# A change to a kernel

A Trainium2 kernel in raw Bass. Each change is traced through the code before it is run; then its result is given, and at the end why.

## The inputs

From the reference program:

~~~python
kernel_name = 'mk_adaln_d1_jaxref_r8_09df8c'
~~~

The reference program's inputs, by name, type and shape:

~~~text
L0_attn_x: float32 [32, 256, 128]
L0_attn_wq: float32 [128, 128]
L0_attn_wk: float32 [128, 128]
L0_attn_wv: float32 [128, 128]
L0_attn_wgq: float32 [128, 64]
L0_attn_wgk: float32 [128, 64]
L0_attn_wgv: float32 [128, 64]
L0_attn_r_out_w: float32 [64, 128]
L0_attn_gate_local_w: float32 [16, 8]
L0_attn_gate_remote_w: float32 [16, 8]
L0_attn_w_out: float32 [128, 128]
L0_ffn_gate_w1: float32 [128, 128]
L0_ffn_gate_b1: float32 [128]
L0_ffn_gate_w2: float32 [8, 128]
L0_ffn_gate_b2: float32 [8]
L0_ffn_W1: float32 [512, 128]
L0_ffn_b1: float32 [512]
L0_ffn_W2: float32 [128, 512]
L0_ffn_b2: float32 [128]
L0_ffn_TW1: float32 [8, 512, 128]
L0_ffn_Tb1: float32 [8, 512]
L0_ffn_TW2: float32 [8, 128, 512]
L0_ffn_Tb2: float32 [8, 128]
L0_c: float32 [32, 128]
L0_wmod: float32 [128, 768]
~~~

## The kernel

This version passes the check below. Parts that the changes do not touch are left out, as marked.

~~~python
from contextlib import ExitStack
import numpy as np
import concourse.bass as bass
from concourse import mybir
F32 = mybir.dt.float32
ALU = mybir.AluOpType
ACT = mybir.ActivationFunctionType
AX = mybir.AxisListType
P = 128
D = 128
H, HD = 16, 8
LH = 8
W = 32
NL = 64
E = 8
HALF = 2 * W
BIG = 1e30
def adaln_block(nc, ins, out):
    x_d = ins["L0_attn_x"]
    B, S, _ = x_d.shape
    F = ins["L0_ffn_W1"].shape[0]
    T = S // P
    NB = S // W
    BT = P // W
    POOL = S // NL
    G = H // 4
    LG = LH // 4
    J = P // E
    GB = 8
    NG = B // GB
    FC = F // P
    KW = S + W
    SCALE = float(HD) ** -0.5
    N_KBD = 16 * G
    N_VBD = 16 * 4
    with ExitStack() as ctx:
        def sb(name, shape, dt=F32):
            return ctx.enter_context(nc.sbuf_tensor(name, shape, dt))
        def sem(name):
            return ctx.enter_context(nc.semaphore(name))
        SB = [ctx.enter_context(nc.psum_tensor(f"SB{k}", [P, 512], F32)) for k in range(4)]
        WB = [ctx.enter_context(nc.psum_tensor(f"WB{k}", [P, 512], F32)) for k in range(4)]
        wq, wk = sb("wq", [P, D]), sb("wk", [P, D])
        wv = sb("wv", [P, D])
# ... lines 45 to 50 left out
        tri, tri4, w_out, wqT, wv_in, gate_cols = (early[:, k, :] for k in range(6))
        c_rows, silu_a, silu_b, silu_c, ga_sign, ga_abs = (early[0:B, k, :] for k in range(6, 12))
        gb_sign, gb_abs = early[:, 12, 0:B], early[:, 12, B:2 * B]
        PT = sb("PT", [P, G * 2 * S + 2 * P])
        wmod = PT[:, 0:6 * D]
        W1 = PT[:, 6 * D:6 * D + F].rearrange("p (c h) -> p c h", c=F // P)
        W2 = PT[:, 6 * D + F:6 * D + 2 * F]
        gate_w1, gate_w2, ga_row = (PT[0:n, 6 * D + 2 * F + k * P:6 * D + 2 * F + (k + 1) * P]
                                    for k, n in enumerate((P, E, B)))
        gate_col = sb("gate_col", [P, 2])
        gate_w1T, gate_w2T = sb("gate_w1T", [P, D]), sb("gate_w2T", [P, E])
        gate_b1, gate_b2 = sb("gate_b1", [P, 1]), sb("gate_b2", [E, 1])
        b1_col, b2_col = sb("b1_col", [P, FC]), sb("b2_col", [P, 1])
        tb1, tb2 = sb("tb1", [E, F]), sb("tb2", [E, D])
        W1T, W2T = sb("W1T", [P, F]), sb("W2T", [P, FC, D])
        TW1 = sb("TW1", [P, F // J, D])
        TW2 = sb("TW2", [P, D // J, F])
        ident = sb("ident", [P, P])
        quad = sb("quad", [P, 4])
# ... lines 70 to 72 left out
        jmask = sb("jmask", [P, J])
        gate_w = sb("gate_w", [P, 2, D])
        cur = sb("cur", [P, W])
        win = sb("win", [P, HALF])
# ... lines 77 to 79 left out
        saT, ca1T, sbT, cb1T, gbT = (sb(n, [P, B]) for n in ("saT", "ca1T", "sbT", "cb1T", "gbT"))
        GA = sb("GA", [P, B * D])
        x_all = sb("x_all", [P, B * S])
        h2T = sb("h2T", [P, B * S])
        hsum = sb("hsum", [P, B])
# ... lines 85 to 90 left out
        QT = [sb(f"QT{k}", [P, S]) for k in range(2)]
        K_ch = sb("K_ch", [P, S])
        KM = sb("KM", [P, 4, S])
        bd_scale = sb("bd_scale", [P, 4])
        KBD = sb("KBD", [P, H, KW])
        mask_rows = sb("mask_rows", [P, KW])
        GQT, GKT = sb("GQT", [P, S]), sb("GKT", [NL, NL])
        GKBD = sb("GKBD", [P, LH, NL])
        V_rows = sb("V_rows", [P, T, D])
        VBD = sb("VBD", [P, NB, 4, HD * G])
        GVBD = sb("GVBD", [P, 2, LG, W])
        mx, lmx = sb("mx", [P, 4, 8]), sb("lmx", [P, T, LH])
        PlA, PlB = sb("PlA", [P, 1, LH * W]), sb("PlB", [P, 2, LH * W])
        PL = sb("PL", [P, LG, S + P])
# ... lines 105 to 110 left out
        gT = sb("gT", [E, B])
        e_rows = sb("e_rows", [E, E, J])
        Gd = sb("Gd", [P, NG * J * GB])
        mb1T, mb2T, gmb2T = sb("mb1T", [P, FC, B]), sb("mb2T", [P, B]), sb("gmb2T", [P, B])
        mW1 = KBD[:].rearrange("p h k -> p (h k)")[:, 0:GB * F].rearrange("p (b f) -> p b f", b=GB)
        mW2 = GA[:].rearrange("p (c b h) -> p c b h", c=FC, b=GB)
# ... lines 117 to 141 left out
        (stat_d, aggr_d, eps_d, rstd_d_s, xn_d_s, x2T_done, h2T_ready, hid_done, hid_summed) = (
            sem(n) for n in ("stat_d", "aggr_d", "eps_d", "rstd_d_s", "xn_d_s", "x2T_done", "h2T_ready",
                             "hid_done", "hid_summed"))
        (g_done, g_ready, mix_done, mixed, ffn1_done, gelu_done, ffn2_done, fT_ready, fin_done, o_ready) = (
            sem(n) for n in ("g_done", "g_ready", "mix_done", "mixed", "ffn1_done", "gelu_done", "ffn2_done",
                             "fT_ready", "fin_done", "o_ready"))
        stored = [sem(f"stored{k}") for k in range(2)]
        def bc(ap, shape, *axes):
            for a in axes:
                ap = ap.unsqueeze(a)
            return ap.to_broadcast(shape)
        def at_least(eng, s, value):
            if not isinstance(value, int) or value > 0:
                eng.wait_ge(s, value)
# ... lines 156 to 162 left out
        def pipeline(eng, step, after=None):
            for it in range(4):
                step(it)
                if after is not None:
                    after(it)
            with eng.Fori(4, B) as it:
                step(it)
            for it in range(B, B + 4):
                step(it)
        def has(it, lag):
            return not isinstance(it, int) or 0 <= it - lag < B
        PT_BANKS = SB
        ga_dram = nc.dram_tensor("ga_rows", (B, D), F32, kind="Internal").ap()
        v_dram = nc.dram_tensor("v_rows", (S, 4, HD * G), F32, kind="Internal").ap()
        block = ctx.enter_context(nc.Block())
        def column(a):
            return a.rearrange("(p a) -> p a", a=1)
# ... lines 180 to 191 left out
        ] + [(b1_col[:, c:c + 1], column(ins["L0_ffn_b1"][c * P:(c + 1) * P])) for c in range(FC)] + [
            (r_out[0:NL, 0, :], ins["L0_attn_r_out_w"]), (r_out[NL:P, 1, :], ins["L0_attn_r_out_w"]),
        ]
        N_MOD, N_ATTN, N_W, N_TW = 16 * len(mod_w), 16 * len(attn_w), 16 * len(rest_w), 16 * 2 * E
        @block.sync
        def _(sp):
            def load_x(b):
                sp.dma_start(x_all[:, bass.ds(b * S, S)].rearrange("p (t d) -> p t d", t=T),
                             x_d[bass.ds(b, 1)].rearrange("b (t p) d -> p (b t) d", p=P)).then_inc(x_loaded, 16)
            def load(weights, loaded):
                for dst, src in weights:
                    sp.dma_start(dst[:] if not isinstance(dst, bass.AP) else dst, src).then_inc(loaded, 16)
            load_x(0)
            load(mod_w, mod_loaded)
            load(attn_w, attn_loaded)
            def step(it):
                if has(it, 0):
                    sp.wait_ge(x_loaded, 16 * (it + 1))
                    if not isinstance(it, int) or it + 1 < B:
                        load_x(it + 1)
                if has(it, 1):
                    sp.wait_ge(vrows_ready, it)
                    sp.dma_start(v_dram.rearrange("(t p) h n -> p t (h n)", p=P), V_rows[:]).then_inc(v_stored, 16)
                    sp.wait_ge(km_ready, it)
                    for g in range(G):
                        sp.dma_start(KBD[W * g:W * g + W, 4 * g:4 * g + 4, W:KW], KM[W * g:W * g + W]
                                     ).then_inc(kbd_loaded, 16)
                    sp.wait_ge(v_stored, 16 * it)
                    sp.wait_ge(pv_done, it)
                    for h in range(4):
                        sp.dma_start(VBD[W * h:W * h + W, :, h, :], v_dram[:, h, :].rearrange("(k c) n -> c k n", c=W)
                                     ).then_inc(vbd_loaded, 16)
            step(0)
            sp.wait_ge(zeros_ready, 1)
            load(rest_w, w_loaded)
            sp.wait_ge(zeros_ready, 2)
            sp.wait_ge(masks_ready, 1)
            for q in range(4):
                heads = slice(8, 16) if q < 2 else slice(0, 8)
                sp.dma_start(KBD[W * q:W * q + W, heads, :], bc(mask_rows[W * q:W * q + W, :], [W, 8, KW], 1)
                             ).then_inc(masks_loaded, 16)
            step(1)
            step(2)
            with sp.Fori(3, B - 1) as it:
                step(it)
            step(B - 1)
            step(B)
            with sp.Fori(0, NG) as g:
                for j in range(GB):
                    sp.wait_ge(o_ready, g * GB + (j + 1))
                    sp.dma_start(out[bass.ds(g * GB + j, 1)].rearrange("b (t p) d -> p (b t) d", p=P),
                                 o_sb[j % 2][:].rearrange("p (t d) -> p t d", t=T)).then_inc(stored[j % 2], 16)
            for k in range(2):
                sp.wait_ge(stored[k], 16 * B // 2)
        @block.gpsimd
        def _(pool):
            nc.gpsimd.memset(ident[:], 0.0).then_inc(mask_ready, 1)
            pool.wait_ge(mask_ready, 1)
            nc.gpsimd.affine_select(out=ident[:], in_=ident[:], compare_op=ALU.not_equal, fill=1.0, base=0,
                                    pattern=[[-1, P]], channel_multiplier=1).then_inc(mask_ready, 1)
            nc.gpsimd.memset(minus_half[:], -0.5).then_inc(mask_ready, 1)
            nc.gpsimd.memset(eps_row[:], 1e-5).then_inc(mask_ready, 1)
            nc.gpsimd.memset(r_out[:], 0.0).then_inc(zeros_ready, 1)
            pool.wait_ge(mask_ready, 4)
            def inv_std(b, aggr, mv, ve, eps, rstd, rstd_s):
                pool.wait_ge(aggr, T * (b + 1))
                nc.gpsimd.tensor_tensor(ve[:], mv[:, :, 1], eps_row[:], ALU.add).then_inc(eps, 1)
                pool.wait_ge(eps, b + 1)
                nc.gpsimd.tensor_tensor(rstd[:], ve[:], minus_half[:], ALU.pow).then_inc(rstd_s, 1)
            def step(it):
                if has(it, 1):
                    b = it - 1
                    pool.wait_ge(k_ready, b + 1)
                    nc.gpsimd.tensor_tensor(KM[:], bc(K_ch[:], [P, 4, S], 1), bc(bd_scale[:], [P, 4, S], 2), ALU.mult
                                            ).then_inc(km_ready, 1)
                if has(it, 0):
                    inv_std(it, aggr_a, mv_a, ve_a, eps_a, rstd_a, rstd_a_s)
                if has(it, 4):
                    inv_std(it - 4, aggr_d, mv_d, ve_d, eps_d, rstd_d, rstd_d_s)
                if has(it, 1):
                    b = it - 1
                    pool.wait_ge(gq_ready, 2 * (b + 1))
                    nc.gpsimd.tensor_tensor(GKBD[0:NL], bc(GKT[:], [NL, LH, NL], 1),
                                            bc(head[0:NL, 0:LH], [NL, LH, NL], 2), ALU.mult).then_inc(gkbd_ready, 1)
                if has(it, 3):
                    b = it - 3
                    pool.wait_ge(yga_ready, b + 1)
                    xb = x_all[:, bass.ds(b * S, S)]
                    nc.gpsimd.tensor_tensor(xb, xb, y_ga[:], ALU.add).then_inc(x1_ready, 1)
                if has(it, 2):
                    b = it - 2
                    pool.wait_ge(ag_ready, b + 1)
                    pool.wait_ge(remg_ready, b + 1)
                    at_least(pool, y_done, b)
                    nc.gpsimd.tensor_tensor(attT[:], a_gated[:], rem_g[:], ALU.add).then_inc(att_ready, 1)
            def after(it):
                if it == 0:
                    nc.gpsimd.memset(tri[:], 1.0).then_inc(mask_ready, 1)
                    pool.wait_ge(mask_ready, 5)
                    nc.gpsimd.affine_select(out=tri[:], in_=tri[:], compare_op=ALU.is_ge, fill=0.0, base=0,
                                            pattern=[[-1, P]], channel_multiplier=1).then_inc(mask_ready, 1)
                    nc.gpsimd.memset(KBD[:], 0.0).then_inc(zeros_ready, 1)
                    nc.gpsimd.memset(VBD[:], 0.0).then_inc(pv_done, 1)
                    pool.wait_ge(head_ready, 1)
                if it == 1:
                    pool.wait_ge(ga_ready, 1)
                    pool.dma_start(ga_dram, ga_row).then_inc(ga_stored, 16)
                    pool.wait_ge(ga_stored, 16)
                    pool.dma_start(GA[:], bc(ga_dram.rearrange("b d -> (b d)"), [P, B * D], 0)).then_inc(ga_loaded, 16)
                for e in (2 * it, 2 * it + 1):
                    pool.dma_start(TW1[J * e:J * e + J], ins["L0_ffn_TW1"][e].rearrange("(i j) h -> j i h", j=J)
                                   ).then_inc(tw_loaded, 16)
                    pool.dma_start(TW2[J * e:J * e + J], ins["L0_ffn_TW2"][e].rearrange("(i j) f -> j i f", j=J)
                                   ).then_inc(tw_loaded, 16)
            pipeline(pool, step, after)
        @block.scalar
        def _(act):
# ... lines 309 to 315 left out
            def step(it):
# ... lines 317 to 353 left out
                if has(it, 4):
# ... lines 355 to 359 left out
                    nc.scalar.activation(SB[1][:, 0:S], SB[1][:, 0:S], ACT.Relu, bias=gate_b1[:],
                                         accum_out=hsum[:, bass.ds(b, 1)]).then_inc(hid_summed, 1)
                if has(it, 0):
                    act.wait_ge(xT_done, it + 1)
                    at_least(act, hp_ready, it)
                    if isinstance(it, int) and it == 0:
                        act.wait_ge(mod_ready, 1)
                    nc.scalar.activation(hT[:], SB[0][:, 0:S], ACT.Identity, scale=ca1T[:, bass.ds(it, 1)],
                                         bias=saT[:, bass.ds(it, 1)]).then_inc(hT_ready, 1)
                if has(it, 1):
                    b = it - 1
# ... lines 371 to 379 left out
            def after(it):
                if it == 0:
                    act.wait_ge(wqT_done, 1)
                    nc.scalar.copy(wqT, SB[1][:, 0:D]).then_inc(wqT_ready, 1)
                    act.wait_ge(gate_w_done, 1)
                    for k in range(2):
                        nc.scalar.copy(gate_w[:, k, :].rearrange("p (h d) -> p h d", d=HD),
                                       bc(SB[2][:, k * H:(k + 1) * H], [P, H, HD], 2)).then_inc(gate_w_ready, 1)
                if it == 1:
                    act.wait_ge(wT_done, 1)
                    nc.scalar.copy(W1T[:], WB[3][:]).then_inc(wT_ready, 1)
                    act.wait_ge(wT_done, 2)
                    nc.scalar.copy(W2T[:].rearrange("p c h -> p (c h)"), WB[3][:]).then_inc(wT_ready, 1)
                    act.wait_ge(wT_done, 3)
                    nc.scalar.copy(gate_w1T[:], WB[3][:, 0:P]).then_inc(wT_ready, 1)
                    nc.scalar.copy(gate_w2T[:], WB[3][:, P:P + E]).then_inc(wT_ready, 1)
# ... lines 396 to 406 left out
        def _(dve):
            n = [0]
            chain = sem("setup_chain")
            def then(ins_):
                n[0] += 1
                ins_.then_inc(chain, 1)
                dve.wait_ge(chain, n[0])
            dve.wait_ge(silu_exp, 1)
            then(nc.vector.tensor_scalar(silu_b[:], silu_a[:], 1.0, None, ALU.add))
            then(nc.vector.reciprocal(silu_c[:], silu_b[:]))
            nc.vector.tensor_tensor(silu_b[:], silu_c[:], c_rows[:], ALU.mult).then_inc(silu_ready, 1)
            dve.wait_ge(mask_ready, 2)
            then(nc.vector.tensor_reduce(quad[:], ident[:].rearrange("p (h c) -> p h c", h=4), AX.X, ALU.add))
            then(nc.vector.tensor_reduce(head[:], ident[:].rearrange("p (h d) -> p h d", d=HD), AX.X, ALU.add))
            then(nc.vector.tensor_reduce(bd_scale[:], head[:].rearrange("p (g h) -> p h g", h=4), AX.X, ALU.add))
            then(nc.vector.tensor_scalar(bd_scale[:], bd_scale[:], SCALE, None, ALU.mult))
            nc.vector.memset(wait_carrier[:], 0.0).then_inc(head_ready, 1)
            dve.wait_ge(mod_done, 1)
            for dst, k, add in ((saT, 0, 0.0), (ca1T, 1, 1.0), (sbT, 2, 0.0), (cb1T, 3, 1.0)):
                then(nc.vector.tensor_scalar(dst[:], WB[0][:, k * B:(k + 1) * B], add, None, ALU.add))
            nc.vector.memset(wait_carrier[:], 0.0).then_inc(mod_ready, 1)
            def stats(src, st, stat, mv, aggr, b):
                for t in range(T):
                    nc.vector.bn_stats(st[:, t, :], src[:, t * D:(t + 1) * D]).then_inc(stat, 1)
# ... lines 431 to 459 left out
            def step(it):
# ... lines 461 to 467 left out
                    dve.wait_ge(rstd_a_s, it + 1)
                    at_least(dve, xT_done, it)
                    normed(x_all[:, bass.ds(it * S, S)], mv_a, rstd_a, xn_a, xn_a_s)
                if has(it, 4):
                    b = it - 4
                    dve.wait_ge(rstd_d_s, b + 1)
                    at_least(dve, x2T_done, b)
# ... lines 475 to 526 left out
                        if k < 3:
                            maximum(b, k + 1)
                        lowered(b, k)
            def after(it):
                if it == 0:
                    dve.wait_ge(attn_loaded, N_ATTN)
                    then(nc.vector.tensor_copy(wv[:].rearrange("p (h d g) -> p g h d", h=4, d=HD),
                                               wv_in[:].rearrange("p (g h d) -> p g h d", g=G, h=4)))
                    then(nc.vector.tensor_tensor(gate_cols[:, 0:2 * H].rearrange("p (k h) -> p k h", k=2), bc(head[:], [P, 2, H], 1),
                                                 bc(gate_col[:], [P, 2, H], 2), ALU.mult))
                    nc.vector.tensor_scalar(w_out_half[:], w_out[:], 0.5, None, ALU.mult).then_inc(attn_w_ready, 1)
                    for g, sign, size, dst in ((WB[2][0:B, 0:D], ga_sign, ga_abs, ga_row), (WB[2][:, P:P + B], gb_sign, gb_abs, gbT)):
                        then(nc.vector.tensor_scalar(sign[:], g, 0.0, 2.0, ALU.is_ge, ALU.mult))
                        then(nc.vector.scalar_tensor_tensor(size[:], sign[:], -1.0, g, ALU.add, ALU.mult))
                        then(nc.vector.tensor_scalar(size[:], size[:], 0.25, None, ALU.max))
                        then(nc.vector.scalar_tensor_tensor(dst[:], sign[:], -1.0, size[:], ALU.add, ALU.mult))
                    nc.vector.memset(wait_carrier[:], 0.0).then_inc(ga_ready, 1)
                    dve.wait_ge(mask_ready, 6)
                    then(nc.vector.tensor_copy(ones_bd[:].rearrange("p (h d) -> p h d", h=4), bc(quad[:], [P, 4, HD], 2)))
                    then(nc.vector.tensor_scalar(pool_bd[:], ones_bd[:], 1.0 / POOL, None, ALU.mult))
                    then(nc.vector.tensor_tensor(tri4[:].rearrange("p (k c) -> p k c", k=4), tri[:].rearrange("p (k c) -> p k c", k=4),
                                                 bc(quad[:], [P, 4, W], 2), ALU.mult))
                    then(nc.vector.tensor_reduce(cur[:], tri4[:].rearrange("p (k c) -> p c k", k=4), AX.X, ALU.add))
                    then(nc.vector.tensor_scalar(win[:, 0:W], cur[:], -BIG, None, ALU.mult))
                    then(nc.vector.tensor_scalar(win[:, W:HALF], cur[:], 1.0, BIG, ALU.subtract, ALU.mult))
                    for q in range(4):
                        rows = slice(W * q, W * q + W)
                        first = 0 if q % 2 == 0 else W
                        then(nc.vector.tensor_copy(mask_rows[rows, first:first + S].rearrange("p (k j) -> p k j", j=HALF),
                                                   bc(win[rows, :], [W, S // HALF, HALF], 1)))
                        if q % 2 == 0:
                            then(nc.vector.tensor_copy(mask_rows[rows, S:KW], win[rows, 0:W]))
                            then(nc.vector.memset(mask_rows[rows, 0:W], -BIG))
                        else:
                            then(nc.vector.tensor_copy(mask_rows[rows, 0:W], win[rows, W:HALF]))
                    for k, half in ((0, slice(64, P)), (1, slice(0, 64))):
                        then(nc.vector.tensor_copy(QT[k][half, :].rearrange("p (n j) -> p n j", j=64), bc(ident[half, half], [64, S // 64, 64], 1)))
                    then(nc.vector.tensor_copy(GQT[NL:P, :].rearrange("p (n k) -> p n k", k=POOL), bc(ident[NL:P, NL:P], [NL, NL, POOL], 2)))
                    then(nc.vector.tensor_scalar(GKBD[NL:P], bc(tri[NL:P, NL:P], [NL, LH, NL], 1), 1.0, BIG, ALU.subtract, ALU.mult))
                    then(nc.vector.tensor_copy(e_rows[:], bc(ident[0:E, 0:E], [E, E, J], 2)))
                    then(nc.vector.tensor_reduce(jmask[:], ident[:].rearrange("p (e j) -> p j e", j=J), AX.X, ALU.add))
                    nc.vector.memset(wait_carrier[:], 0.0).then_inc(masks_ready, 1)
            pipeline(dve, step, after)
            dve.wait_ge(g_done, 1)
            nc.vector.tensor_scalar(gT[:], SB[0][0:E, 0:B], 1.0 / S, gate_b2[:], ALU.mult, ALU.add).then_inc(g_ready, 1)
            dve.wait_ge(g_done, 2)
            for g in range(NG):
                nc.vector.tensor_tensor(Gd[:, g * J * GB:(g + 1) * J * GB].rearrange("p (j b) -> p j b", j=J),
                                        bc(SB[1][:, g * GB:(g + 1) * GB], [P, J, GB], 1), bc(jmask[:], [P, J, GB], 2),
                                        ALU.mult).then_inc(g_ready, 1)
            dve.wait_ge(g_done, 3)
            for c in range(FC):
                nc.vector.tensor_scalar(mb1T[:, c, :], SB[2][:, c * B:(c + 1) * B], b1_col[:, c:c + 1], None, ALU.add
                                        ).then_inc(g_ready, 1)
            then(nc.vector.tensor_scalar(mb2T[:], SB[2][:, FC * B:(FC + 1) * B], b2_col[:], None, ALU.add))
            nc.vector.tensor_tensor(gmb2T[:], mb2T[:], gbT[:], ALU.mult).then_inc(g_ready, 1)
            def mixed_rows(g, m):
                dve.wait_ge(mix_done, g * 16 + (m + 1))
                psum = (WB if m < 8 else SB)[m % 4][:].rearrange("p (r b) -> p r b", b=GB)
                if m < 8:
                    dst = mW1[:, :, m * 64:(m + 1) * 64].rearrange("p b r -> p r b")
                    base = W1T[:, m * 64:(m + 1) * 64]
                else:
                    c, half = divmod(m - 8, 2)
                    dst = mW2[:, c, :, half * 64:half * 64 + 64].rearrange("p b r -> p r b")
                    base = W2T[:, c, half * 64:half * 64 + 64]
                nc.vector.tensor_tensor(dst, psum, bc(base, [P, 64, GB], 2), ALU.add).then_inc(mixed, 1)
            def out_row(g, j):
                dve.wait_ge(fin_done, g * GB + (j + 1))
                if j >= 2:
                    dve.wait_ge(stored[j % 2], g * (16 * GB // 2) + 16 * (j // 2))
                nc.vector.tensor_tensor(o_sb[j % 2][:], SB[2 + j % 2][:, 0:S], x_all[:, bass.ds((g * GB + j) * S, S)],
                                        ALU.add).then_inc(o_ready, 1)
            def group(g, last):
                for m in range(8, 16):
                    mixed_rows(g, m)
                for j in range(GB):
                    dve.wait_ge(ffn2_done, g * GB + (j + 1))
                    if j >= 2:
                        dve.wait_ge(fin_done, g * GB + (j - 1))
                    nc.vector.tensor_scalar(fT[j % 2][:], SB[j % 2][:, 0:S], gbT[:, bass.ds(g * GB + j, 1)],
                                            gmb2T[:, bass.ds(g * GB + j, 1)], ALU.mult, ALU.add).then_inc(fT_ready, 1)
                    if not last and j >= GB - 2:
                        for m in range(4 * (j - GB + 2), 4 * (j - GB + 3)):
                            mixed_rows(g + 1, m)
                    if j >= 1:
                        out_row(g, j - 1)
                out_row(g, GB - 1)
                for k in range(2):
                    dve.wait_ge(stored[k], (g + 1) * (16 * GB // 2))
            dve.wait_ge(g_ready, 1 + NG + FC + 1)
            for m in range(8):
                mixed_rows(0, m)
            with dve.Fori(0, NG - 1) as g:
                group(g, False)
            group(NG - 1, True)
        @block.tensor
        def _(pe):
# ... lines 625 to 749 left out
            def step(it):
                if has(it, 1):
                    projections(it)
                if has(it, 2):
                    latent_T(it)
                    probs_T(it)
                    latent_values(it)
                if has(it, 1):
                    latent_value_rows(it)
                if has(it, 3):
                    b = it - 3
                    pe.wait_ge(att_ready, b + 1)
                    bank_free(pe, it, (1, vrows_ready, 1, 1))
                    for t in range(T):
                        last = mm(WB[3][:, t * P:(t + 1) * P], attT[:, t * P:(t + 1) * P], w_out_half[:], start=True,
                                  stop=True)
                    last.then_inc(y_done, 1)
                if has(it, 4):
                    pe.wait_ge(xn_d_s, T * (it - 4 + 1))
                    bank_free(pe, it, (2, pt_copied, 4, 1), (5, h2T_ready, 1, 1))
                    for t in range(T):
                        last = nc.tensor.transpose(SB[0][:, t * P:(t + 1) * P], xn_d[:, t, :], ident[:])
                    last.then_inc(x2T_done, 1)
                if has(it, 2):
                    values(it)
                    pe.wait_ge(remn_ready, it - 2 + 1)
                    bank_free(pe, it, (3, yga_ready, 1, 1), (1, vrows_ready, 1, 1))
                    for t in range(T):
                        last = mm(WB[3][:, t * P:(t + 1) * P], r_out[:, t, :], rem_n[:], start=True, stop=True)
                    last.then_inc(rem_done, 1)
                if has(it, 4):
                    b = it - 4
                    pe.wait_ge(h2T_ready, b + 1)
                    bank_free(pe, it, (2, pt_copied, 4, 2), (5, hid_summed, 1, 1))
                    mm(SB[1][:, 0:S], gate_w1T[:], h2T[:, bass.ds(b * S, S)], start=True, stop=True
                       ).then_inc(hid_done, 1)
                if has(it, 0):
                    pe.wait_ge(xn_a_s, T * (it + 1))
                    bank_free(pe, it, (4, h2T_ready, 1, 1), (2, pt_copied, 4, 1), (1, hT_ready, 1, 1))
                    for t in range(T):
                        last = nc.tensor.transpose(SB[0][:, t * P:(t + 1) * P], xn_a[:, t, :], ident[:])
                    last.then_inc(xT_done, 1)
                if has(it, 1):
                    latent_scores(it)
                    scores(it)
            def after(it):
                if it == 0:
                    pe.wait_ge(attn_loaded, N_ATTN)
                    nc.tensor.transpose(SB[1][:, 0:D], wq[:], ident[:]).then_inc(wqT_done, 1)
                    pe.wait_ge(wqT_ready, 1)
                    pe.wait_ge(attn_w_ready, 1)
                    mm(SB[2][:, 0:2 * H], wqT, gate_cols[:, 0:2 * H], start=True, stop=True).then_inc(gate_w_done, 1)
                if it == 1:
                    pe.wait_ge(w_loaded, N_W)
                    pe.wait_ge(vrows_ready, 1)
                    for c in range(FC):
                        last = nc.tensor.transpose(WB[3][:, c * P:(c + 1) * P], W1[:, c, :], ident[:])
                    last.then_inc(wT_done, 1)
                    pe.wait_ge(wT_ready, 1)
                    for c in range(FC):
                        last = nc.tensor.transpose(WB[3][:, c * P:(c + 1) * P], W2[:, c * P:(c + 1) * P], ident[:])
                    last.then_inc(wT_done, 1)
                    pe.wait_ge(wT_ready, 2)
                    nc.tensor.transpose(WB[3][:, 0:P], gate_w1, ident[:])
                    nc.tensor.transpose(WB[3][:, P:P + E], gate_w2, ident[0:E, 0:E]).then_inc(wT_done, 1)
            pipeline(pe, step, after)
            pe.wait_ge(hid_summed, B)
            pe.wait_ge(yga_ready, B)
            mm(SB[0][0:E, 0:B], gate_w2T[:], hsum[:], start=True, stop=True).then_inc(g_done, 1)
            pe.wait_ge(g_ready, 1)
            mm(SB[1][:, 0:B], e_rows[:].rearrange("e k j -> e (k j)"), gT[:], start=True, stop=True).then_inc(g_done, 1)
            for c in range(FC):
                mm(SB[2][:, c * B:(c + 1) * B], tb1[:, c * P:(c + 1) * P], gT[:], start=True, stop=True)
            mm(SB[2][:, FC * B:(FC + 1) * B], tb2[:], gT[:], start=True, stop=True).then_inc(g_done, 1)
            def mix(g, m):
                for k in range(4):
                    if m < 8:
                        lhsT = TW1[:, 4 * m + k, :]
                    else:
                        c, half = divmod(m - 8, 2)
                        lhsT = TW2[:, 4 * half + k, c * P:(c + 1) * P]
                    last = mm((WB if m < 8 else SB)[m % 4][:, k * P:(k + 1) * P], lhsT,
                              Gd[:, bass.ds(g * (J * GB), J * GB)], start=True, stop=True)
                last.then_inc(mix_done, 1)
            def ffn1(g, j):
                if j < 2:
                    pe.wait_ge(mixed, g * 16 + 8)
                else:
                    pe.wait_ge(gelu_done, g * (FC * GB) + FC * (j - 1))
                for c in range(FC):
                    last = mm(WB[2 * (j % 2) + c // 2][:, (c % 2) * S:(c % 2 + 1) * S], mW1[:, j, c * P:(c + 1) * P],
                              h2T[:, bass.ds((g * GB + j) * S, S)], start=True, stop=True)
                last.then_inc(ffn1_done, 1)
# ... lines 843 to 855 left out
                for t in range(T):
                    last = nc.tensor.transpose(SB[2 + j % 2][:, t * P:(t + 1) * P], fT[j % 2][:, t * P:(t + 1) * P], ident[:])
                last.then_inc(fin_done, 1)
            def group(g, last):
                for m in range(8, 16):
                    if m >= 12:
                        pe.wait_ge(mixed, g * 16 + (m - 3))
                    mix(g, m)
                for j in range(GB):
                    ffn2(g, j)
                    if j + 2 < GB:
                        ffn1(g, j + 2)
                    if not last and j == GB - 2:
                        for m in range(4):
                            if m % 2 == 0:
                                pe.wait_ge(gelu_done, g * (FC * GB) + FC * (GB - 1 + m // 2))
                            mix(g + 1, m)
                    if not last and j == GB - 1:
                        for m in range(4, 8):
                            pe.wait_ge(mixed, g * 16 + (16 + m - 3))
                            mix(g + 1, m)
                    if j >= 1:
                        final_T(g, j - 1)
                final_T(g, GB - 1)
                if not last:
                    ffn1(g + 1, 0)
                    ffn1(g + 1, 1)
                    pe.wait_ge(o_ready, (g + 1) * GB)
            pe.wait_ge(tw_loaded, N_TW)
            pe.wait_ge(g_ready, 1 + NG + FC + 1)
            for m in range(8):
                if m >= 4:
                    pe.wait_ge(mixed, m - 3)
                mix(0, m)
            ffn1(0, 0)
            ffn1(0, 1)
            with pe.Fori(0, NG - 1) as g:
                group(g, False)
            group(NG - 1, True)
_NAMES = ["L0_attn_x", "L0_attn_wq", "L0_attn_wk", "L0_attn_wv", "L0_attn_wgq", "L0_attn_wgk", "L0_attn_wgv",
# ... lines 896 to 898 left out
def kernel(**inputs):
# ... lines 900 to 902 left out
    arrays, ins = {}, {}
    for name in _NAMES:
        a = np.ascontiguousarray(inputs[name])
        arrays[f"in_{name}"] = a
        ins[name] = nc.dram_tensor(f"in_{name}", a.shape, mybir.dt.from_np(a.dtype), kind="ExternalInput").ap()
    x = arrays["in_L0_attn_x"]
    out = nc.dram_tensor("out_x", x.shape, mybir.dt.from_np(x.dtype), kind="ExternalOutput").ap()
# ... lines 910 to 913 left out
~~~

## The check

Each version is built for the chip and then run in the instruction-level simulator with its race detector on. The run must end, and the outputs must be finite and agree with the reference within bounds. A version can fail by a data race, a semaphore race, a deadlock, NaN or inf, wrong values, a read of memory that it has not written, or a refusal by the build. The simulator fills memory that was never written with NaN and refuses most reads of bytes that still belong to an earlier tile.

## Change 1, to the kernel above

~~~diff
--- before.py
+++ after.py
@@ -169,6 +169,8 @@
                 step(it)
             for it in range(B, B + 4):
                 step(it)
+                if after is not None:
+                    after(it)
         def has(it, lag):
             return not isinstance(it, int) or 0 <= it - lag < B
         PT_BANKS = SB
@@ -192,6 +194,8 @@
         ] + [(b1_col[:, c:c + 1], column(ins["L0_ffn_b1"][c * P:(c + 1) * P])) for c in range(FC)] + [
             (r_out[0:NL, 0, :], ins["L0_attn_r_out_w"]), (r_out[NL:P, 1, :], ins["L0_attn_r_out_w"]),
         ]
+        N_G0 = 1 + 1 + FC + 1
+        N_G = N_G0 + 1 + (NG - 1) + FC + 1
         N_MOD, N_ATTN, N_W, N_TW = 16 * len(mod_w), 16 * len(attn_w), 16 * len(rest_w), 16 * 2 * E
         @block.sync
         def _(sp):
@@ -252,7 +256,17 @@
             nc.gpsimd.memset(minus_half[:], -0.5).then_inc(mask_ready, 1)
             nc.gpsimd.memset(eps_row[:], 1e-5).then_inc(mask_ready, 1)
             nc.gpsimd.memset(r_out[:], 0.0).then_inc(zeros_ready, 1)
-            pool.wait_ge(mask_ready, 4)
+            nc.gpsimd.memset(tri[:], 1.0).then_inc(mask_ready, 1)
+            nc.gpsimd.memset(KBD[:], 0.0).then_inc(zeros_ready, 1)
+            pool.wait_ge(mask_ready, 5)
+            nc.gpsimd.affine_select(out=tri[:], in_=tri[:], compare_op=ALU.is_ge, fill=0.0, base=0,
+                                    pattern=[[-1, P]], channel_multiplier=1).then_inc(mask_ready, 1)
+            nc.gpsimd.memset(VBD[:], 0.0).then_inc(pv_done, 1)
+            def load_experts(e):
+                pool.dma_start(TW1[J * e:J * e + J], ins["L0_ffn_TW1"][e].rearrange("(i j) h -> j i h", j=J)
+                               ).then_inc(tw_loaded, 16)
+                pool.dma_start(TW2[J * e:J * e + J], ins["L0_ffn_TW2"][e].rearrange("(i j) f -> j i f", j=J)
+                               ).then_inc(tw_loaded, 16)
             def inv_std(b, aggr, mv, ve, eps, rstd, rstd_s):
                 pool.wait_ge(aggr, T * (b + 1))
                 nc.gpsimd.tensor_tensor(ve[:], mv[:, :, 1], eps_row[:], ALU.add).then_inc(eps, 1)
@@ -286,23 +300,15 @@
                     nc.gpsimd.tensor_tensor(attT[:], a_gated[:], rem_g[:], ALU.add).then_inc(att_ready, 1)
             def after(it):
                 if it == 0:
-                    nc.gpsimd.memset(tri[:], 1.0).then_inc(mask_ready, 1)
-                    pool.wait_ge(mask_ready, 5)
-                    nc.gpsimd.affine_select(out=tri[:], in_=tri[:], compare_op=ALU.is_ge, fill=0.0, base=0,
-                                            pattern=[[-1, P]], channel_multiplier=1).then_inc(mask_ready, 1)
-                    nc.gpsimd.memset(KBD[:], 0.0).then_inc(zeros_ready, 1)
-                    nc.gpsimd.memset(VBD[:], 0.0).then_inc(pv_done, 1)
                     pool.wait_ge(head_ready, 1)
                 if it == 1:
                     pool.wait_ge(ga_ready, 1)
                     pool.dma_start(ga_dram, ga_row).then_inc(ga_stored, 16)
                     pool.wait_ge(ga_stored, 16)
                     pool.dma_start(GA[:], bc(ga_dram.rearrange("b d -> (b d)"), [P, B * D], 0)).then_inc(ga_loaded, 16)
-                for e in (2 * it, 2 * it + 1):
-                    pool.dma_start(TW1[J * e:J * e + J], ins["L0_ffn_TW1"][e].rearrange("(i j) h -> j i h", j=J)
-                                   ).then_inc(tw_loaded, 16)
-                    pool.dma_start(TW2[J * e:J * e + J], ins["L0_ffn_TW2"][e].rearrange("(i j) f -> j i f", j=J)
-                                   ).then_inc(tw_loaded, 16)
+                if 1 <= it < 4:
+                    for e in range(E * (it - 1) // 3, E * it // 3):
+                        load_experts(e)
             pipeline(pool, step, after)
         @block.scalar
         def _(act):
@@ -363,7 +369,7 @@
                     act.wait_ge(xT_done, it + 1)
                     at_least(act, hp_ready, it)
                     if isinstance(it, int) and it == 0:
-                        act.wait_ge(mod_ready, 1)
+                        act.wait_ge(mod_ready, 4)
                     nc.scalar.activation(hT[:], SB[0][:, 0:S], ACT.Identity, scale=ca1T[:, bass.ds(it, 1)],
                                          bias=saT[:, bass.ds(it, 1)]).then_inc(hT_ready, 1)
                 if has(it, 1):
@@ -407,24 +413,26 @@
         def _(dve):
             n = [0]
             chain = sem("setup_chain")
-            def then(ins_):
+            def beside(ins_):
                 n[0] += 1
                 ins_.then_inc(chain, 1)
+            def then(ins_):
+                beside(ins_)
                 dve.wait_ge(chain, n[0])
             dve.wait_ge(silu_exp, 1)
             then(nc.vector.tensor_scalar(silu_b[:], silu_a[:], 1.0, None, ALU.add))
             then(nc.vector.reciprocal(silu_c[:], silu_b[:]))
             nc.vector.tensor_tensor(silu_b[:], silu_c[:], c_rows[:], ALU.mult).then_inc(silu_ready, 1)
             dve.wait_ge(mask_ready, 2)
-            then(nc.vector.tensor_reduce(quad[:], ident[:].rearrange("p (h c) -> p h c", h=4), AX.X, ALU.add))
+            beside(nc.vector.tensor_reduce(quad[:], ident[:].rearrange("p (h c) -> p h c", h=4), AX.X, ALU.add))
             then(nc.vector.tensor_reduce(head[:], ident[:].rearrange("p (h d) -> p h d", d=HD), AX.X, ALU.add))
             then(nc.vector.tensor_reduce(bd_scale[:], head[:].rearrange("p (g h) -> p h g", h=4), AX.X, ALU.add))
             then(nc.vector.tensor_scalar(bd_scale[:], bd_scale[:], SCALE, None, ALU.mult))
             nc.vector.memset(wait_carrier[:], 0.0).then_inc(head_ready, 1)
-            dve.wait_ge(mod_done, 1)
-            for dst, k, add in ((saT, 0, 0.0), (ca1T, 1, 1.0), (sbT, 2, 0.0), (cb1T, 3, 1.0)):
-                then(nc.vector.tensor_scalar(dst[:], WB[0][:, k * B:(k + 1) * B], add, None, ALU.add))
-            nc.vector.memset(wait_carrier[:], 0.0).then_inc(mod_ready, 1)
+            def modulation():
+                dve.wait_ge(mod_done, 1)
+                for dst, k, add in ((saT, 0, 0.0), (ca1T, 1, 1.0), (sbT, 2, 0.0), (cb1T, 3, 1.0)):
+                    nc.vector.tensor_scalar(dst[:], WB[0][:, k * B:(k + 1) * B], add, None, ALU.add).then_inc(mod_ready, 1)
             def stats(src, st, stat, mv, aggr, b):
                 for t in range(T):
                     nc.vector.bn_stats(st[:, t, :], src[:, t * D:(t + 1) * D]).then_inc(stat, 1)
@@ -468,6 +476,8 @@
                     dve.wait_ge(rstd_a_s, it + 1)
                     at_least(dve, xT_done, it)
                     normed(x_all[:, bass.ds(it * S, S)], mv_a, rstd_a, xn_a, xn_a_s)
+                    if isinstance(it, int) and it == 0:
+                        modulation()
                 if has(it, 4):
                     b = it - 4
                     dve.wait_ge(rstd_d_s, b + 1)
@@ -527,10 +537,48 @@
                         if k < 3:
                             maximum(b, k + 1)
                         lowered(b, k)
+            def mixed_rows(g, m):
+                dve.wait_ge(mix_done, g * 16 + (m + 1))
+                psum = (WB if m < 8 else SB)[m % 4][:].rearrange("p (r b) -> p r b", b=GB)
+                if m < 8:
+                    dst = mW1[:, :, m * 64:(m + 1) * 64].rearrange("p b r -> p r b")
+                    base = W1T[:, m * 64:(m + 1) * 64]
+                else:
+                    c, half = divmod(m - 8, 2)
+                    dst = mW2[:, c, :, half * 64:half * 64 + 64].rearrange("p b r -> p r b")
+                    base = W2T[:, c, half * 64:half * 64 + 64]
+                nc.vector.tensor_tensor(dst, psum, bc(base, [P, 64, GB], 2), ALU.add).then_inc(mixed, 1)
+            def experts(g0, g1, done):
+                cols = slice(g0 * GB, g1 * GB)
+                n_b = (g1 - g0) * GB
+                dve.wait_ge(g_done, done + 1)
+                nc.vector.tensor_scalar(gT[:, cols], WB[2][0:E, 0:n_b] if g0 == 0 else SB[0][0:E, 0:n_b], 1.0 / S,
+                                        gate_b2[:], ALU.mult, ALU.add).then_inc(g_ready, 1)
+                dve.wait_ge(g_done, done + 2)
+                rows, biases = (WB[2], WB[2][:, n_b:]) if g0 == 0 else (SB[1], SB[2][:])
+                for g in range(g0, g1):
+                    nc.vector.tensor_tensor(Gd[:, g * J * GB:(g + 1) * J * GB].rearrange("p (j b) -> p j b", j=J),
+                                            bc(rows[:, (g - g0) * GB:(g - g0 + 1) * GB], [P, J, GB], 1),
+                                            bc(jmask[:], [P, J, GB], 2), ALU.mult).then_inc(g_ready, 1)
+                dve.wait_ge(g_done, done + 3)
+                for c in range(FC):
+                    nc.vector.tensor_scalar(mb1T[:, c, cols], biases[:, c * n_b:(c + 1) * n_b], b1_col[:, c:c + 1], None,
+                                            ALU.add).then_inc(g_ready, 1)
+                then(nc.vector.tensor_scalar(mb2T[:, cols], biases[:, FC * n_b:(FC + 1) * n_b], b2_col[:], None, ALU.add))
+                nc.vector.tensor_tensor(gmb2T[:, cols], mb2T[:, cols], gbT[:, cols], ALU.mult).then_inc(g_ready, 1)
             def after(it):
+                if it == B + 1:
+                    experts(0, 1, 0)
+                if it == B + 2:
+                    for m in range(2):
+                        mixed_rows(0, m)
+                if it == B + 3:
+                    for m in range(2, 8):
+                        mixed_rows(0, m)
+                    experts(1, NG, 3)
                 if it == 0:
                     dve.wait_ge(attn_loaded, N_ATTN)
-                    then(nc.vector.tensor_copy(wv[:].rearrange("p (h d g) -> p g h d", h=4, d=HD),
+                    beside(nc.vector.tensor_copy(wv[:].rearrange("p (h d g) -> p g h d", h=4, d=HD),
                                                wv_in[:].rearrange("p (g h d) -> p g h d", g=G, h=4)))
                     then(nc.vector.tensor_tensor(gate_cols[:, 0:2 * H].rearrange("p (k h) -> p k h", k=2), bc(head[:], [P, 2, H], 1),
                                                  bc(gate_col[:], [P, 2, H], 2), ALU.mult))
@@ -547,50 +595,26 @@
                     then(nc.vector.tensor_tensor(tri4[:].rearrange("p (k c) -> p k c", k=4), tri[:].rearrange("p (k c) -> p k c", k=4),
                                                  bc(quad[:], [P, 4, W], 2), ALU.mult))
                     then(nc.vector.tensor_reduce(cur[:], tri4[:].rearrange("p (k c) -> p c k", k=4), AX.X, ALU.add))
-                    then(nc.vector.tensor_scalar(win[:, 0:W], cur[:], -BIG, None, ALU.mult))
+                    beside(nc.vector.tensor_scalar(win[:, 0:W], cur[:], -BIG, None, ALU.mult))
                     then(nc.vector.tensor_scalar(win[:, W:HALF], cur[:], 1.0, BIG, ALU.subtract, ALU.mult))
                     for q in range(4):
                         rows = slice(W * q, W * q + W)
                         first = 0 if q % 2 == 0 else W
-                        then(nc.vector.tensor_copy(mask_rows[rows, first:first + S].rearrange("p (k j) -> p k j", j=HALF),
+                        beside(nc.vector.tensor_copy(mask_rows[rows, first:first + S].rearrange("p (k j) -> p k j", j=HALF),
                                                    bc(win[rows, :], [W, S // HALF, HALF], 1)))
                         if q % 2 == 0:
-                            then(nc.vector.tensor_copy(mask_rows[rows, S:KW], win[rows, 0:W]))
+                            beside(nc.vector.tensor_copy(mask_rows[rows, S:KW], win[rows, 0:W]))
                             then(nc.vector.memset(mask_rows[rows, 0:W], -BIG))
                         else:
-                            then(nc.vector.tensor_copy(mask_rows[rows, 0:W], win[rows, W:HALF]))
+                            beside(nc.vector.tensor_copy(mask_rows[rows, 0:W], win[rows, W:HALF]))
                     for k, half in ((0, slice(64, P)), (1, slice(0, 64))):
-                        then(nc.vector.tensor_copy(QT[k][half, :].rearrange("p (n j) -> p n j", j=64), bc(ident[half, half], [64, S // 64, 64], 1)))
-                    then(nc.vector.tensor_copy(GQT[NL:P, :].rearrange("p (n k) -> p n k", k=POOL), bc(ident[NL:P, NL:P], [NL, NL, POOL], 2)))
-                    then(nc.vector.tensor_scalar(GKBD[NL:P], bc(tri[NL:P, NL:P], [NL, LH, NL], 1), 1.0, BIG, ALU.subtract, ALU.mult))
-                    then(nc.vector.tensor_copy(e_rows[:], bc(ident[0:E, 0:E], [E, E, J], 2)))
+                        beside(nc.vector.tensor_copy(QT[k][half, :].rearrange("p (n j) -> p n j", j=64), bc(ident[half, half], [64, S // 64, 64], 1)))
+                    beside(nc.vector.tensor_copy(GQT[NL:P, :].rearrange("p (n k) -> p n k", k=POOL), bc(ident[NL:P, NL:P], [NL, NL, POOL], 2)))
+                    beside(nc.vector.tensor_scalar(GKBD[NL:P], bc(tri[NL:P, NL:P], [NL, LH, NL], 1), 1.0, BIG, ALU.subtract, ALU.mult))
+                    beside(nc.vector.tensor_copy(e_rows[:], bc(ident[0:E, 0:E], [E, E, J], 2)))
                     then(nc.vector.tensor_reduce(jmask[:], ident[:].rearrange("p (e j) -> p j e", j=J), AX.X, ALU.add))
                     nc.vector.memset(wait_carrier[:], 0.0).then_inc(masks_ready, 1)
             pipeline(dve, step, after)
-            dve.wait_ge(g_done, 1)
-            nc.vector.tensor_scalar(gT[:], SB[0][0:E, 0:B], 1.0 / S, gate_b2[:], ALU.mult, ALU.add).then_inc(g_ready, 1)
-            dve.wait_ge(g_done, 2)
-            for g in range(NG):
-                nc.vector.tensor_tensor(Gd[:, g * J * GB:(g + 1) * J * GB].rearrange("p (j b) -> p j b", j=J),
-                                        bc(SB[1][:, g * GB:(g + 1) * GB], [P, J, GB], 1), bc(jmask[:], [P, J, GB], 2),
-                                        ALU.mult).then_inc(g_ready, 1)
-            dve.wait_ge(g_done, 3)
-            for c in range(FC):
-                nc.vector.tensor_scalar(mb1T[:, c, :], SB[2][:, c * B:(c + 1) * B], b1_col[:, c:c + 1], None, ALU.add
-                                        ).then_inc(g_ready, 1)
-            then(nc.vector.tensor_scalar(mb2T[:], SB[2][:, FC * B:(FC + 1) * B], b2_col[:], None, ALU.add))
-            nc.vector.tensor_tensor(gmb2T[:], mb2T[:], gbT[:], ALU.mult).then_inc(g_ready, 1)
-            def mixed_rows(g, m):
-                dve.wait_ge(mix_done, g * 16 + (m + 1))
-                psum = (WB if m < 8 else SB)[m % 4][:].rearrange("p (r b) -> p r b", b=GB)
-                if m < 8:
-                    dst = mW1[:, :, m * 64:(m + 1) * 64].rearrange("p b r -> p r b")
-                    base = W1T[:, m * 64:(m + 1) * 64]
-                else:
-                    c, half = divmod(m - 8, 2)
-                    dst = mW2[:, c, :, half * 64:half * 64 + 64].rearrange("p b r -> p r b")
-                    base = W2T[:, c, half * 64:half * 64 + 64]
-                nc.vector.tensor_tensor(dst, psum, bc(base, [P, 64, GB], 2), ALU.add).then_inc(mixed, 1)
             def out_row(g, j):
                 dve.wait_ge(fin_done, g * GB + (j + 1))
                 if j >= 2:
@@ -614,9 +638,7 @@
                 out_row(g, GB - 1)
                 for k in range(2):
                     dve.wait_ge(stored[k], (g + 1) * (16 * GB // 2))
-            dve.wait_ge(g_ready, 1 + NG + FC + 1)
-            for m in range(8):
-                mixed_rows(0, m)
+            dve.wait_ge(g_ready, N_G)
             with dve.Fori(0, NG - 1) as g:
                 group(g, False)
             group(NG - 1, True)
@@ -792,35 +814,6 @@
                 if has(it, 1):
                     latent_scores(it)
                     scores(it)
-            def after(it):
-                if it == 0:
-                    pe.wait_ge(attn_loaded, N_ATTN)
-                    nc.tensor.transpose(SB[1][:, 0:D], wq[:], ident[:]).then_inc(wqT_done, 1)
-                    pe.wait_ge(wqT_ready, 1)
-                    pe.wait_ge(attn_w_ready, 1)
-                    mm(SB[2][:, 0:2 * H], wqT, gate_cols[:, 0:2 * H], start=True, stop=True).then_inc(gate_w_done, 1)
-                if it == 1:
-                    pe.wait_ge(w_loaded, N_W)
-                    pe.wait_ge(vrows_ready, 1)
-                    for c in range(FC):
-                        last = nc.tensor.transpose(WB[3][:, c * P:(c + 1) * P], W1[:, c, :], ident[:])
-                    last.then_inc(wT_done, 1)
-                    pe.wait_ge(wT_ready, 1)
-                    for c in range(FC):
-                        last = nc.tensor.transpose(WB[3][:, c * P:(c + 1) * P], W2[:, c * P:(c + 1) * P], ident[:])
-                    last.then_inc(wT_done, 1)
-                    pe.wait_ge(wT_ready, 2)
-                    nc.tensor.transpose(WB[3][:, 0:P], gate_w1, ident[:])
-                    nc.tensor.transpose(WB[3][:, P:P + E], gate_w2, ident[0:E, 0:E]).then_inc(wT_done, 1)
-            pipeline(pe, step, after)
-            pe.wait_ge(hid_summed, B)
-            pe.wait_ge(yga_ready, B)
-            mm(SB[0][0:E, 0:B], gate_w2T[:], hsum[:], start=True, stop=True).then_inc(g_done, 1)
-            pe.wait_ge(g_ready, 1)
-            mm(SB[1][:, 0:B], e_rows[:].rearrange("e k j -> e (k j)"), gT[:], start=True, stop=True).then_inc(g_done, 1)
-            for c in range(FC):
-                mm(SB[2][:, c * B:(c + 1) * B], tb1[:, c * P:(c + 1) * P], gT[:], start=True, stop=True)
-            mm(SB[2][:, FC * B:(FC + 1) * B], tb2[:], gT[:], start=True, stop=True).then_inc(g_done, 1)
             def mix(g, m):
                 for k in range(4):
                     if m < 8:
@@ -856,6 +849,57 @@
                 for t in range(T):
                     last = nc.tensor.transpose(SB[2 + j % 2][:, t * P:(t + 1) * P], fT[j % 2][:, t * P:(t + 1) * P], ident[:])
                 last.then_inc(fin_done, 1)
+            def experts(g0, g1, ready):
+                cols = slice(g0 * GB, g1 * GB)
+                n_b = (g1 - g0) * GB
+                pe.wait_ge(hid_summed, g1 * GB)
+                bank = WB[2] if g0 == 0 else SB[0]
+                mm(bank[0:E, 0:n_b], gate_w2T[:], hsum[:, cols], start=True, stop=True).then_inc(g_done, 1)
+                pe.wait_ge(g_ready, ready + 1)
+                rows, biases = (WB[2], WB[2][:, n_b:]) if g0 == 0 else (SB[1], SB[2][:])
+                mm(rows[:, 0:n_b], e_rows[:].rearrange("e k j -> e (k j)"), gT[:, cols], start=True, stop=True
+                   ).then_inc(g_done, 1)
+                for c in range(FC):
+                    mm(biases[:, c * n_b:(c + 1) * n_b], tb1[:, c * P:(c + 1) * P], gT[:, cols], start=True, stop=True)
+                mm(biases[:, FC * n_b:(FC + 1) * n_b], tb2[:], gT[:, cols], start=True, stop=True).then_inc(g_done, 1)
+            def after(it):
+                if it == B + 1:
+                    pe.wait_ge(tg_ready, B)
+                    experts(0, 1, 0)
+                if it == B + 2:
+                    pe.wait_ge(tw_loaded, N_TW)
+                    pe.wait_ge(g_ready, N_G0)
+                    pe.wait_ge(yga_ready, B)
+                    for m in range(4):
+                        mix(0, m)
+                if it == B + 3:
+                    for m in range(4, 8):
+                        pe.wait_ge(mixed, m - 3)
+                        mix(0, m)
+                    experts(1, NG, N_G0)
+                    ffn1(0, 0)
+                    ffn1(0, 1)
+                    pe.wait_ge(g_ready, N_G)
+                if it == 0:
+                    pe.wait_ge(attn_loaded, N_ATTN)
+                    nc.tensor.transpose(SB[1][:, 0:D], wq[:], ident[:]).then_inc(wqT_done, 1)
+                    pe.wait_ge(wqT_ready, 1)
+                    pe.wait_ge(attn_w_ready, 1)
+                    mm(SB[2][:, 0:2 * H], wqT, gate_cols[:, 0:2 * H], start=True, stop=True).then_inc(gate_w_done, 1)
+                if it == 1:
+                    pe.wait_ge(w_loaded, N_W)
+                    pe.wait_ge(vrows_ready, 1)
+                    for c in range(FC):
+                        last = nc.tensor.transpose(WB[3][:, c * P:(c + 1) * P], W1[:, c, :], ident[:])
+                    last.then_inc(wT_done, 1)
+                    pe.wait_ge(wT_ready, 1)
+                    for c in range(FC):
+                        last = nc.tensor.transpose(WB[3][:, c * P:(c + 1) * P], W2[:, c * P:(c + 1) * P], ident[:])
+                    last.then_inc(wT_done, 1)
+                    pe.wait_ge(wT_ready, 2)
+                    nc.tensor.transpose(WB[3][:, 0:P], gate_w1, ident[:])
+                    nc.tensor.transpose(WB[3][:, P:P + E], gate_w2, ident[0:E, 0:E]).then_inc(wT_done, 1)
+            pipeline(pe, step, after)
             def group(g, last):
                 for m in range(8, 16):
                     if m >= 12:
@@ -881,14 +925,6 @@
                     ffn1(g + 1, 0)
                     ffn1(g + 1, 1)
                     pe.wait_ge(o_ready, (g + 1) * GB)
-            pe.wait_ge(tw_loaded, N_TW)
-            pe.wait_ge(g_ready, 1 + NG + FC + 1)
-            for m in range(8):
-                if m >= 4:
-                    pe.wait_ge(mixed, m - 3)
-                mix(0, m)
-            ffn1(0, 0)
-            ffn1(0, 1)
             with pe.Fori(0, NG - 1) as g:
                 group(g, False)
             group(NG - 1, True)
~~~

### Trace

1. Hunks in order.
- `pipeline`: `after(it)` now also runs for `it` = B..B+3.
- New constants `N_G0`, `N_G`.
- Pool setup: `tri`, `KBD`, `VBD` memsets and `affine_select` move ahead of the pipeline, and the wait 4 becomes 5. `load_experts` fills `TW1`, `TW2`.
- Pool `after`: loads now happen at `it` 1..3.
- ACT: `mod_ready` wait goes from 1 to 4.
- DVE: `beside` (increment without wait), and `modulation()` (reads `WB[0]`, writes `saT`, `ca1T`, `sbT`, `cb1T`) moves after `normed` of trip 0.
- DVE `mixed_rows` moves up. New `experts` reads `WB[2]` for group 0 and `SB[0..2]` for the rest, writing `gT`, `Gd`, `mb1T`, `mb2T`, `gmb2T`. `after` gets B+1..B+3.
- DVE mask setup: many `then` become `beside`.
- DVE tail: the old expert block is removed, and the wait becomes `N_G`.
- PE: `after` moves down; new `experts`; mixes and first `ffn1` move into B+2 and B+3; the old tail is removed.

2. Sizes. `W1T` [P, F] is copied from a whole 512-column bank, so F = 512 and FC = 4. `ffn1` puts two S in a bank, so S = 256 and T = 2. `mW2` views `GA` (B*128) as 4*8*128 = 4096, so B = 32 and NG = 4.

3. Pool setup. `mask_ready` counts: ident memset 1, select 2, `minus_half` 3, `eps_row` 4, `tri` 5, select 6. The wait for 5 covers `tri` and `eps_row`. DVE's waits at 2 and 6 still name the same writes. `zeros_ready` is 1 by `r_out`, then 2 by `KBD`, both in Pool order, as SP expects. Could the earlier `KBD` or `VBD` memset hit `early`? In the passing version those memsets ran beside DVE's reads of `tri` in its `after(0)`, released by the select that precedes them, so an overlap would have raced there already. `pv_done` still gets its first increment from `VBD`, and PE's later increments need `vbd_loaded`.

4. Expert loads. `it`=1: 0..1; `it`=2: 16//3 = 5, so 2..4; `it`=3: 5..7. Eight experts times two DMAs is 256 = `N_TW` (16*2*8). Tail trips fail `1 <= it < 4`. Count holds.

5. Modulation. DVE signals `xn_a_s` before it reads `WB[0]`. Can PE overwrite `WB[0]` first? The printed parts of PE trip 0 touch `SB[0]`, `SB[1]`, `SB[2]`. `hT_ready` needs `act.wait_ge(mod_ready, 4)`, and `attn_w_ready` comes from a later DVE instruction; `pe.wait_ge(attn_w_ready, 1)` in `after(0)` stands before trip 1. That closes the bank. The four increments to 4 match four loop turns.

6. `beside`. `quad` is followed by `then(head)`, waiting for chain 2: covered. `wv` is covered by the `gate_cols` wait. Both halves of `win` are covered by the second half's wait. Mask rows, q = 0: `beside` copy writes columns 0:256, `beside` copy writes 256:288, then `memset(mask_rows[rows, 0:W], -BIG)` writes 0:32. Is the first copy complete before the memset writes 0:32? The only wait follows the memset. This is a same-engine write after write with overlapping bytes. The Trainium skill's Vector page says the drain is no visibility fence and measures read-after-write as stale; for write-after-write it gives no statement. It stays open as a possible race. For q odd, `first` = 32 gives 32:288 and 0:32, disjoint. The last copies are followed by `then(jmask)`, which waits for all before `masks_ready`.

7. Counts for the experts. DVE call one increments `g_ready`: 1 (gT), 1 (Gd), 4 (mb1T), 1 (gmb2T) = 7 = `N_G0`. Call two: 1+3+4+1 = 9, total 16 = `N_G` (7+1+3+4+1). PE `g_done` per call: gT product, rows, biases = 3, matching `done` 0 and 3. The second call waits for `ready + 1` = 8 after 7. Counts agree.

8. PE call one, trip B+1, with n_b = 8. First matmul writes `WB[2][0:8, 0:8]`, `g_done` = 1. DVE reads it, `g_ready` = 1, and PE waits for that. Then `rows, biases = (WB[2], WB[2][:, n_b:])`. Rows matmul writes `WB[2]` columns 0:8 and raises `g_done` to 2. Then, with no wait between, four bias matmuls write `WB[2]` columns 8:16, 16:24, 24:32, 32:40, and the fifth writes 40:48, raising `g_done` to 3.

9. DVE side of the same moment. `dve.wait_ge(g_done, done + 2)` passes at 2, and the `Gd` `tensor_tensor` reads `rows[:, 0:8]`, that is `WB[2]` on all 128 partitions. Does something hold the PE bias writes until that read ends? PE's next wait is at B+2, `pe.wait_ge(g_ready, N_G0)`, after all five. Does something hold DVE until the biases are done? Its wait for `done + 3` comes only after the `Gd` instruction. So a VectorE read and TensorE writes share one bank and all four quadrants without any order.

10. Are disjoint columns enough? The Trainium skill's PSUM page says no: two engines on one bank and quadrant collide also at disjoint columns, with PSUM_COLLISION and wrong data, and the guard must go by bank. The removed block had rows in `SB[1]` and biases in `SB[2]`, two banks, so the same semaphores sufficed there. Here they do not.

11. PE call two, trip B+3: gate product in `SB[0]`, rows in `SB[1]`, biases in `SB[2]`, with `rows` read while `SB[2]` is written. Different banks, so this call has no such conflict. `hid_summed` of 32 covers ACT's last use of `SB[1]`.

12. First mixes. `WB[2]` is rewritten by mix(0, 2) only after `g_ready` 7, and `WB[3]` after `yga_ready` B. `mixed_rows` writes `mW1` over `KBD`, whose last `scores` ran at trip B on PE, before `mix_done`; matmuls complete in program order. `mW2` over `GA` is still written only in `group`. `h2T` for `ffn1(0, 0)` dates from trip 4. ACT's wait before the gelu is in left-out lines.

13. Mix waits at B+3: m = 4 needs `mixed` 1, which DVE gives at its B+2 (m 0, 1); m = 6 needs 3, given by DVE B+3. DVE's `mixed_rows(0, 4)` needs `mix_done` 5, supplied by mix 4, which needs only `mixed` 1. No cycle shows in these lines.

14. Weighing. The `WB[2]` overlap in steps 8 to 10 lacks an ordering edge on every schedule: the release of DVE's read and the bias matmuls both follow the same rows matmul. The `mask_rows` overwrite is met earlier in time but rests on an unstated rule; it would be of the same class. No count error or deadlock appears. A data race is expected, with the PSUM bank conflict on `WB[2]` between `Gd` and the bias matmuls as the firm ground.

Verdict before the run: it fails with a data race (chance of passing: 10 in 100).

### Result

The version failed with a data race.

~~~text
RaceCondition: Single-core race (core 0)
WRITE(mask_rows) without proper synchronization with prior op WRITE(mask_rows) which is DVE instruction #39, but this WRITE is only synchronized with DVE instructions through #38.
Prior Instruction I-1035 : DVE TensorCopy wait:S[setup_chain]>=22 out=[dt.float32@mask_rows_set:[[288, 32], [1, 256]]] in=[dt.float32@win_set:[[64, 32], [0, 4], [1, 64]]]  update:S[setup_chain]++1
Current Instruction I-1037 : DVE Memset out=[dt.float32@mask_rows_set:[[288, 32], [1, 32]]] mode=Const constant=4048155338  update:S[setup_chain]++1
~~~

## Trying a fix

Step 6 found it: I-1035 is the q = 0 copy whose `beside` leaves #39 unwaited; I-1037 is the memset, synchronised through #38. That copy needs `then`. Steps 8 to 10 found a second missing order on `WB[2]`; the bias matmuls must wait for the `Gd` increments.

~~~diff
--- before.py
+++ after.py
@@ -601,5 +601,5 @@
                         rows = slice(W * q, W * q + W)
                         first = 0 if q % 2 == 0 else W
-                        beside(nc.vector.tensor_copy(mask_rows[rows, first:first + S].rearrange("p (k j) -> p k j", j=HALF),
+                        then(nc.vector.tensor_copy(mask_rows[rows, first:first + S].rearrange("p (k j) -> p k j", j=HALF),
                                                    bc(win[rows, :], [W, S // HALF, HALF], 1)))
                         if q % 2 == 0:
@@ -860,4 +860,5 @@
                 mm(rows[:, 0:n_b], e_rows[:].rearrange("e k j -> e (k j)"), gT[:, cols], start=True, stop=True
                    ).then_inc(g_done, 1)
+                pe.wait_ge(g_ready, ready + 1 + (g1 - g0))
                 for c in range(FC):
                     mm(biases[:, c * n_b:(c + 1) * n_b], tb1[:, c * P:(c + 1) * P], gT[:, cols], start=True, stop=True)
~~~

`then` completes the wide copy before the memset, and no count changes. The new PE wait asks for `g_ready` 2 in call one and 11 in call two; DVE reaches both after `g_done` 2 and 5, which the rows matmuls already give, so no cycle arises. The remaining risk is a further fault in the left-out steps around the moved tail, such as another user of `WB[2]` or a wait in the scalar block. Chance of passing: 70 in 100.

The patched version passed the check.

The pass confirms that the patched version has the missing order on `mask_rows`. It does not show that the `WB[2]` wait was needed, as no run tested that hunk alone, nor was the version run on a chip. The patch cures both, with more order than needed. Call two also holds its `SB[2]` bias matmuls behind `Gd` reads of `SB[1]`, and the wide copies of odd q now wait although their columns 32:288 are disjoint from the 0:32 of the next copy. Separate banks for call one's rows and biases would let its bias matmuls run beside the `Gd` read, but whether a bank is free at trip B+1 rests on left-out lines.

## Why change 1 failed

The checker's rule, from the message, is that overlapping writes of DVE need a completion wait or an explicit drain between them; queue order alone does not count. Before the change, `then` on both copies gave that wait.

For `WB[2]` the rule is the Trainium skill's PSUM page: two engines are kept apart by bank and quadrant, whatever the columns. Separate banks protected the removed block.

Chip harm from the `mask_rows` pair is unclear. The Vector page measures stale same-engine read-after-write, which one intervening DVE op removed; here the copy to `S:KW` intervenes.

The trace in hindsight. The forecast was right, but step 14 took the `WB[2]` overlap as "the firm ground"; the message reports the `mask_rows` pair. Step 6 found that pair exactly and left it open as "a possible race"; the result settles it as a race for the checker. Step 6 also says `then(head)` is "waiting for chain 2"; two SiLU increments precede, so it waits for 4. Step 9 calls `pe.wait_ge(g_ready, N_G0)` PE's next wait; the waits of `step(B + 2)`, such as those on `att_ready` and `xn_d_s`, and the wait on `tw_loaded` come first. All of them stand after the five bias matmuls, so the missing order on `WB[2]` is unchanged.

Steps 8 to 10 named a second fault that the failing run does not show; it was not run alone. By the rule that step 10 cites it can harm a chip, whenever the read and a bias matmul meet in time. Steps 3, 5, 12 and 13 lean partly on left-out lines.

To carry over. When per-instruction waits on DVE are thinned out, compare the column ranges of every pair left without a wait, writes against writes as well as reads, because this checker demands a completion wait or an explicit drain there even on one queue.
